# A change to a kernel

A Trainium2 kernel in Tile for eight cores. Each change is traced through the code before it is run; then its result is given, and at the end why.

## The inputs

From the reference program:

~~~python
kernel_name = 'mk_seq_postln_d1_jaxref_r4_25c299'
_drawn_inputs = setup_float32
def setup_float32(seed: int=0):
    np.random.seed(seed)
    _w = jnp.asarray
    def _L0_attn_setup():
        import jax, jax.numpy as jnp
        import numpy as np
        EPS = 1.1920929e-07
        NUM_HEADS = 16
        SOFTCAP = 50.0
        def rms_norm(x):
            return x * jax.lax.rsqrt(jnp.mean(x * x, axis=-1, keepdims=True) + EPS)
        key = jax.random.key(0)
        ks = jax.random.split(key, 5)
        B, S, D = (2, 512, 256)
        x = jax.random.normal(ks[0], (B, S, D), dtype=jnp.float32)
        w_q = jax.random.normal(ks[1], (D, D), dtype=jnp.float32) * 0.02
        w_k = jax.random.normal(ks[2], (D, D), dtype=jnp.float32) * 0.02
        w_v = jax.random.normal(ks[3], (D, D), dtype=jnp.float32) * 0.02
        w_o = jax.random.normal(ks[4], (D, D), dtype=jnp.float32) * 0.02
        return {'x': x, 'w_q': w_q, 'w_k': w_k, 'w_v': w_v, 'w_o': w_o}
    _L0_attn_in = _L0_attn_setup()
    def _L0_ffn_setup():
        import jax, jax.numpy as jnp
        import numpy as np
        EMB = 256
        FF = 4 * EMB
        def _ternary(w):
            scale = jnp.maximum(jnp.mean(jnp.abs(w)), 1e-08)
            w_t = jnp.clip(jnp.round(w / scale), -1.0, 1.0)
            return w + jax.lax.stop_gradient(w_t - w)
        key = jax.random.key(0)
        kx, k1, k2, kb1, kb2 = jax.random.split(key, 5)
        x = jax.random.normal(kx, (4, 512, EMB), dtype=jnp.float32)
        lim1 = 1.0 / np.sqrt(EMB)
        lim2 = 1.0 / np.sqrt(FF)
        W1 = jax.random.uniform(k1, (FF, EMB), jnp.float32, -lim1, lim1)
        b1 = jax.random.uniform(kb1, (FF,), jnp.float32, -lim1, lim1)
        W2 = jax.random.uniform(k2, (EMB, FF), jnp.float32, -lim2, lim2)
        b2 = jax.random.uniform(kb2, (EMB,), jnp.float32, -lim2, lim2)
        return {'x': x, 'W1': W1, 'b1': b1, 'W2': W2, 'b2': b2}
    _L0_ffn_in = _L0_ffn_setup()
    _d = {'L0_attn_x': _L0_attn_in['x'], 'L0_attn_w_q': _L0_attn_in['w_q'], 'L0_attn_w_k': _L0_attn_in['w_k'], 'L0_attn_w_v': _L0_attn_in['w_v'], 'L0_attn_w_o': _L0_attn_in['w_o'], 'L0_ffn_W1': _L0_ffn_in['W1'], 'L0_ffn_b1': _L0_ffn_in['b1'], 'L0_ffn_W2': _L0_ffn_in['W2'], 'L0_ffn_b2': _L0_ffn_in['b2']}
    _x0 = _d['L0_attn_x']
    _d['L0_attn_x'] = jax.random.normal(jax.random.fold_in(jax.random.key(0), 1), (4, 1024, 256), dtype=_x0.dtype)
    del _x0
    return _d
def setup_float32(seed=0):
    import zlib
    import numpy as np
    out = dict(_drawn_inputs(seed))
    spreads = {}
    factors = {'L0_attn_w_q': 5.643,
     'L0_attn_w_k': 5.554,
     'L0_attn_w_v': 4.208,
     'L0_attn_w_o': 4.227,
     'L0_ffn_b1': 23.418,
     'L0_ffn_b2': 64.0}
    for name, (base, spread) in spreads.items():
        noise = np.random.default_rng([zlib.crc32(name.encode()), seed]).standard_normal(out[name].shape)
        drawn = base * np.exp(spread * noise) if base else spread * noise
        out[name] = jnp.asarray(drawn.astype(out[name].dtype))
    for name, factor in factors.items():
        out[name] = (out[name] * factor).astype(out[name].dtype)
    return out
def setup_inputs():
    return {k: jnp.asarray(v).astype(jnp.bfloat16) for k, v in setup_float32(0).items()}
~~~

## The kernel

This version passes the check below.

~~~python
import numpy as np
import ml_dtypes
import concourse.bass as bass
import concourse.tile as tile
from concourse import mybir
from concourse.libnrt import logical_to_physical_core_id, PhysicalAddress
from concourse.replica_groups import get_dma_mask_from_physical
BF = mybir.dt.bfloat16
F32 = mybir.dt.float32
F16 = mybir.dt.float16
ALU = mybir.AluOpType
ACT = mybir.ActivationFunctionType
AX = mybir.AxisListType
S = 1024
D = 256
NQ = 512
EPS_RMS = 1.1920929e-07
EPS_LN = 1e-5
CAP = 50.0
SHIFT = 4.0
FF = 1024
ORDER = (0, 1, 2, 3)
def input_shard_spec():
    return {"L0_attn_x": (("core_a", "core_b"), None, None)}
def _consts():
    p = np.arange(128)
    b16 = (p[:, None] // 16 == p[None, :] // 16) / 16.0
    sel = np.zeros((4, 128, 128))
    for j in range(4):
        for i in range(16):
            for e in range(2):
                sel[e, 32 * j + i, 32 * j + 16 * e + i] = 1
                sel[2 + e, 32 * j + 16 + i, 32 * j + 16 * e + i] = 1
    i = np.arange(32)
    seen = [np.concatenate([2 * i[None, :] + r >= (p % 64)[:, None]] + 2 * [64 + 2 * i[None, :] + r >= p[:, None]], axis=1)
            for r in range(2)]
    par = np.zeros((128, 2))
    par[:, 0] = (p // 16) % 2 == 0
    par[:, 1] = (p // 16) % 2 == 1
    b = np.concatenate([b16, *seen, sel[0], sel[1], sel[2], sel[3]], axis=1)
    return b.astype(ml_dtypes.bfloat16), par.astype(np.float32)
def _plan(t):
    full = []
    for c in range(t):
        for j in range(4):
            bank = []
            for i in range(4):
                e, kb = divmod(4 * c + i, 2 * t)
                bank.append((e, kb, 128 * i, 0, 128, False))
            full.append((j, bank))
    diag = []
    for j in range(4):
        bank = [(e, 2 * t, 64 * e, 64, 64, False) for e in range(2)]
        for u in range(2):
            at, q = 128 + 96 * u, 64 * u
            for e in range(2):
                bank.append((e, 2 * t + u, at, q, 32, True))
            for e in range(2):
                bank.append((e, 2 * t + u, at + 32 + 32 * e, q + 32, 32, False))
        diag.append((j, bank))
    size = 2 if t < 2 else 3
    groups = [(512, full[i:i + size]) for i in range(0, len(full), size)]
    return groups + [(320, diag[0:2]), (320, diag[2:4])]
def kernel(tc, ins, outs):
    nc = tc.nc
    x = ins["L0_attn_x"]
    out = outs[0]
    pid = nc.partition_id()
    par_r = pid % 2
    cb, cp = _consts()
    cb_d = nc.inline_tensor(cb, name="const_b")
    cp_d = nc.inline_tensor(cp, name="const_p")
    from contextlib import ExitStack
    with ExitStack() as ctx, tc.manual_schedule():
        cst = ctx.enter_context(tc.sbuf_pool(name="cst", bufs=1))
        big = ctx.enter_context(tc.sbuf_pool(name="big", bufs=1))
        wk = ctx.enter_context(tc.sbuf_pool(name="wk", bufs=2))
        ident_t = cst.tile([128, 128], BF, name="ident_t")
        warm = cst.tile([128, 512], BF, name="warm")
        eps_r = cst.tile([128, 1], F32, name="eps_r")
        shift = cst.tile([128, 1], F32, name="shift")
        mhalf = cst.tile([128, 1], F32, name="mhalf")
        junk = cst.tile([128, 1], F32, name="junk")
        nc.gpsimd.memset(eps_r[:], EPS_RMS)
        nc.vector.memset(warm[:], 0.0)
        nc.gpsimd.memset(ident_t[:], 1.0)
        nc.gpsimd.affine_select(out=ident_t[:], in_=ident_t[:], pattern=[[-1, 128]], compare_op=ALU.is_equal,
                                fill=0.0, base=0, channel_multiplier=1)
        ident = ident_t[:]
        c_b = cst.tile([128, 832], BF, name="c_b")
        c_p = cst.tile([128, 2], F32, name="c_p")
        b16 = c_b[:, 0:128]
        xb = big.tile([128, 8, D], BF, name="xb")
        xv = x[0].rearrange("(k p) d -> p k d", p=128)
        wq = big.tile([128, 2, D], BF, name="wq")
        wkk = big.tile([128, 2, D], BF, name="wkk")
        wv = big.tile([128, 2, D], BF, name="wv")
        wo = big.tile([128, 2, D], BF, name="wo")
        w1 = big.tile([128, 8, D], BF, name="w1")
        w2 = big.tile([128, 2, FF], BF, name="w2")
        xq = big.tile([128, 4, D], BF, name="xq")
        nc.sync.dma_start(out=xb[:, 0:4, :], in_=xv[:, 0:4, :])
        nc.scalar.dma_start(out=wkk[:], in_=ins["L0_attn_w_k"].rearrange("(t p) d -> p t d", p=128))
        nc.sync.dma_start(out=xb[:, 4:8, :], in_=xv[:, 4:8, :])
        nc.scalar.dma_start(out=wq[:], in_=ins["L0_attn_w_q"].rearrange("(t p) d -> p t d", p=128))
        nc.sync.dma_start(out=c_b[:], in_=cb_d[:])
        nc.sync.dma_start(out=c_p[:], in_=cp_d[:])
        nc.sync.dma_start(out=wv[:], in_=ins["L0_attn_w_v"].rearrange("(t p) d -> p t d", p=128))
        nc.sync.dma_start(out=xq[:].unsqueeze(2), in_=x[0].rearrange("(t p two) d -> p t two d", p=128, two=2)[:, :, bass.ds(par_r, 1), :])
        nc.sync.dma_start(out=wo[:], in_=ins["L0_attn_w_o"].rearrange("(t p) d -> p t d", p=128))
        nc.sync.dma_start(out=w1[:], in_=ins["L0_ffn_W1"].rearrange("(t p) d -> p t d", p=128))
        nc.sync.dma_start(out=w2[:], in_=ins["L0_ffn_W2"].rearrange("(t p) f -> p t f", p=128))
        nc.scalar.activation(out=junk[:], in_=eps_r[:], func=ACT.Abs_reciprocal_sqrt)
        b1 = cst.tile([128, FF], BF, name="b1")
        b1c = cst.tile([8, 128], BF, name="b1c")
        b1T = cst.tile([128, 8], F32, name="b1T")
        b2 = cst.tile([128, D], BF, name="b2")
        ones_f = cst.tile([128, 128], F32, name="ones_f")
        ones_r = cst.tile([128, 256], BF, name="ones_r")
        vaug = big.tile([128, 8, 16, 32], BF, name="vaug")
        vlow = big.tile([128, 8, 16, 32], BF, name="vlow")
        nc.gpsimd.memset(shift[:], -SHIFT)
        nc.gpsimd.memset(mhalf[:], -0.5)
        nc.gpsimd.memset(vaug[:, :, :, 16:32], 1.0)
        nc.gpsimd.memset(vlow[:], 0.0)
        nc.vector.memset(ones_f[:], 1.0)
        nc.vector.memset(ones_r[:], 1.0)
        nc.vector.memset(b1[:], 0.0)
        nc.sync.dma_start(out=b1[0:1, :], in_=ins["L0_ffn_b1"].rearrange("(o f) -> o f", o=1))
        nc.sync.dma_start(out=b1c[:], in_=ins["L0_ffn_b1"].rearrange("(t p) -> t p", p=128))
        nc.sync.dma_start(out=b2[:], in_=ins["L0_ffn_b2"].rearrange("(o f) -> o f", o=1).to_broadcast([128, D]))
        recv = [big.tile([128, 8, D], BF, name=f"recv{t}") for t in range(4)]
        nc.gpsimd.memset(recv[ORDER[-1]][:], 0.0)
        cc = ctx.enter_context(tc.collective(
            replica_groups=[list(range(8))], shared_outs=[r[:] for r in recv], sems=4))
        xT = big.tile([128, 2, S], BF, name="xT")
        wqT = big.tile([128, 2, D], BF, name="wqT")
        wkT = big.tile([128, 2, D], BF, name="wkT")
        wvT = big.tile([128, 2, D], BF, name="wvT")
        woT = big.tile([128, 2, D], BF, name="woT")
        kT = big.tile([128, 2, S], BF, name="kT")
        qf = big.tile([128, 2, NQ], BF, name="qf")
        qx = [big.tile([128, 2, NQ], BF, name=f"qx{e}") for e in range(2)]
        kz = big.tile([128, 2, 8, 128], BF, name="kz")
        msk = cst.tile([128, 96], BF, name="msk")
        with tc.psum_pool(name="pro", bufs=1) as pro, tc.sbuf_pool(name="prow", bufs=3) as prow:
            def bank(dt, cols, tag="bank", bufs=6):
                return pro.tile([128, cols], dt, name=tag, tag=tag, bufs=bufs)
            def transpose_w(w, wT, tag="bank", bufs=6):
                ps = bank(BF, 1024, tag, bufs)
                for t in range(2):
                    for kt in range(2):
                        nc.tensor.transpose(ps[:, kt * 256 + t * 128: kt * 256 + t * 128 + 128],
                                            w[:, t, kt * 128:(kt + 1) * 128], ident)
                nc.vector.tensor_copy(out=wT[:], in_=ps[:, 0:512].rearrange("p (k d) -> p k d", k=2))
            def transpose_x(half):
                ps = bank(BF, 1024)
                for kt in range(2):
                    for bk in range(4):
                        nc.tensor.transpose(ps[:, kt * 512 + bk * 128:kt * 512 + (bk + 1) * 128],
                                            xb[:, half * 4 + bk, kt * 128:(kt + 1) * 128], ident)
                nc.vector.tensor_copy(out=xT[:, 0, half * 512:(half + 1) * 512], in_=ps[:, 0:512])
                if half == 0:
                    nc.scalar.copy(out=xT[:, 1, half * 512:(half + 1) * 512], in_=ps[:, 512:1024])
                else:
                    nc.vector.tensor_copy(out=xT[:, 1, half * 512:(half + 1) * 512], in_=ps[:, 512:1024])
            wps = bank(F32, 512)
            for _ in range(7):
                nc.tensor.matmul(wps[:], warm[:, 0:128], warm[:], start=True, stop=True)
            transpose_w(wkk, wkT)
            transpose_x(0)
            xTq = xT[:].rearrange("p k (i two) -> p k i two", two=2)
            def project(u):
                kind, T, half, n = u["kind"], u["T"], u["half"], u["n"]
                ps = u["ps"] = bank(F32, 512, u["tag"], u["bufs"])
                for kt in range(2):
                    if kind == "k":
                        rhs = xT[:, kt, half * 512:(half + 1) * 512]
                        w = wkT
                    else:
                        rhs = xTq[:, kt, half * 256:(half + 1) * 256, bass.ds(par_r, 1)].rearrange("p i o -> p (i o)")
                        w = wqT
                    nc.tensor.matmul(ps[:, 0:n], w[:, kt, T * 128:(T + 1) * 128], rhs, start=kt == 0, stop=kt == 1)
                sq = u["sq"] = prow.tile([128, 512], BF, name="sq")
                nc.scalar.activation(out=sq[:, 0:n], in_=ps[:, 0:n], func=ACT.Square)
            def norm(u):
                kind, T, half, n, ps = u["kind"], u["T"], u["half"], u["n"], u["ps"]
                ms = bank(F32, 512, u["tag"], u["bufs"])
                nc.tensor.matmul(ms[:, 0:n], b16, u["sq"][:, 0:n], start=True, stop=True)
                rs = prow.tile([128, 512], F32, name="rs")
                nc.scalar.activation(out=rs[:, 0:n], in_=ms[:, 0:n], func=ACT.Abs_reciprocal_sqrt, bias=eps_r[:])
                dst = kT if kind == "k" else qf
                dst = dst[:, T, half * n:(half + 1) * n]
                nc.vector.tensor_tensor(out=dst, in0=ps[:, 0:n], in1=rs[:, 0:n], op=ALU.mult)
                if kind == "k":
                    eng = nc.vector if (T, half) == (0, 0) else nc.gpsimd
                    low = dst.rearrange("p (k c) -> p k c", c=128)[:, :, 0:64]
                    for e in range(2):
                        eng.tensor_scalar(out=kz[:, T, 4 * half:4 * half + 4, 64 * e:64 * e + 64], in0=low,
                                          scalar1=c_p[:, e:e + 1], scalar2=None, op0=ALU.mult)
                else:
                    for e in range(2):
                        nc.vector.tensor_scalar(out=qx[e][:, T, half * n:(half + 1) * n], in0=dst,
                                                scalar1=c_p[:, e:e + 1], scalar2=None, op0=ALU.mult)
            units = [dict(kind=k, T=T, half=h, n=n, tag="bank", bufs=6)
                     for h in range(2) for T in range(2) for k, n in (("k", 512), ("q", 256))]
            for u in units[-1:]:
                u.update(tag="late", bufs=2)
            project(units[0])
            transpose_w(wq, wqT)
            transpose_x(1)
            project(units[1])
            norm(units[0])
            nc.vector.tensor_copy(
                out=msk[:].unsqueeze(1),
                in_=c_b[:, 128:320].rearrange("p (two i) -> p two i", two=2)[:, bass.ds(par_r, 1), :])
            for i in range(2, len(units)):
                project(units[i])
                norm(units[i - 1])
                if i == 4:
                    transpose_w(wv, wvT)
            norm(units[-1])
        psum = ctx.enter_context(tc.psum_pool(name="ps", bufs=1, reuse_waits="tile"))
        nc.scalar.activation(out=junk[:], in_=eps_r[:], func=ACT.Tanh)
        w1T = big.tile([128, 2, FF], BF, name="w1T")
        w2T = big.tile([128, 8, D], BF, name="w2T")
        def values(kb2):
            ps = psum.tile([128, 512], F32, name="v", tag="m")
            for u in range(2):
                kb = kb2 * 2 + u
                for kt in range(2):
                    nc.tensor.matmul(ps[:, u * 256:(u + 1) * 256], xT[:, kt, kb * 128:(kb + 1) * 128],
                                     wvT[:, kt, :], start=kt == 0, stop=kt == 1)
            nc.vector.tensor_copy(out=vaug[:, kb2 * 2:kb2 * 2 + 2, :, 0:16],
                                  in_=ps[:].rearrange("p (u h i) -> p u h i", u=2, h=16))
            for e in range(2):
                nc.gpsimd.tensor_copy(
                    out=vlow[64 * e:64 * e + 64, 2 * kb2:2 * kb2 + 2].rearrange("p k (h e) i -> p k h e i", e=2)[:, :, :, e, :],
                    in_=vaug[0:64, 2 * kb2:2 * kb2 + 2].rearrange("p k (h e) i -> p k h e i", e=2)[:, :, :, e, :])
        def wo_weights():
            ps = psum.tile([128, 1024], BF, name="m", tag="m")
            for t in range(2):
                for kt in range(2):
                    nc.tensor.transpose(ps[:, kt * 256 + t * 128: kt * 256 + t * 128 + 128],
                                        wo[:, t, kt * 128:(kt + 1) * 128], ident)
            nc.tensor.transpose(ps[:, 512:520], b1c[:], ident[0:8, 0:8])
            nc.vector.tensor_copy(out=woT[:], in_=ps[:, 0:512].rearrange("p (k d) -> p k d", k=2))
            nc.vector.tensor_copy(out=b1T[:], in_=ps[:, 512:520])
        def ternary(w, nm):
            flat = w[:].rearrange("p a b -> p (a b)")
            sums = cst.tile([128, 4], F32, name=f"sum{nm}")
            tot = cst.tile([128, 1], F32, name=f"tot{nm}")
            thr = cst.tile([128, 3], F32, name=f"thr{nm}")
            tn = big.tile([128, 2048], BF, name=f"tn{nm}")
            def absolute(pc):
                nc.vector.tensor_reduce(out=sums[:, pc:pc + 1], in_=flat[:, pc * 512:(pc + 1) * 512], axis=AX.X, op=ALU.add,
                                        apply_absolute_value=True)
            def total():
                nc.vector.tensor_reduce(out=tot[:], in_=sums[:], axis=AX.X, op=ALU.add)
            def threshold():
                pt = psum.tile([128, 512], F32, name="m", tag="m")
                nc.tensor.matmul(pt[:, 0:1], ones_f[:], tot[:], start=True, stop=True)
                nc.vector.tensor_scalar(out=thr[:, 0:1], in0=pt[:, 0:1], scalar1=1.0 / (FF * D), scalar2=1e-8, op0=ALU.mult, op1=ALU.max)
                nc.vector.tensor_scalar(out=thr[:, 1:2], in0=thr[:, 0:1], scalar1=0.5, scalar2=None, op0=ALU.mult)
                nc.vector.tensor_scalar(out=thr[:, 2:3], in0=thr[:, 0:1], scalar1=-0.5, scalar2=None, op0=ALU.mult)
            def cut(pc):
                sl = slice(pc * 512, (pc + 1) * 512)
                neg = wk.tile([128, 512], BF, name="neg")
                nc.vector.tensor_scalar(out=neg[:], in0=flat[:, sl], scalar1=thr[:, 2:3], scalar2=None, op0=ALU.is_lt)
                nc.vector.scalar_tensor_tensor(out=tn[:, sl], in0=flat[:, sl], scalar=thr[:, 1:2], in1=neg[:],
                                               op0=ALU.is_gt, op1=ALU.subtract)
            return tn, [lambda: (absolute(0), absolute(1)), lambda: (absolute(2), absolute(3), total()), threshold,
                        lambda: (cut(0), cut(1)), lambda: (cut(2), cut(3))]
        def w1_transpose(t1, kt):
            t1v = t1[:].rearrange("p (t d) -> p t d", t=8)
            ps = psum.tile([128, 1024], BF, name="m", tag="m")
            for ft in range(8):
                nc.tensor.transpose(ps[:, ft * 128:(ft + 1) * 128], t1v[:, ft, kt * 128:(kt + 1) * 128], ident)
            nc.vector.tensor_copy(out=w1T[:, kt, :], in_=ps[:])
        def w2_transpose(t2, f4):
            t2v = t2[:].rearrange("p (t f) -> p t f", t=2)
            ps = psum.tile([128, 1024], BF, name="m", tag="m")
            for u in range(4):
                for ot in range(2):
                    nc.tensor.transpose(ps[:, u * 256 + ot * 128:u * 256 + ot * 128 + 128],
                                        t2v[:, ot, (f4 * 4 + u) * 128:(f4 * 4 + u + 1) * 128], ident)
            nc.vector.tensor_copy(out=w2T[:, f4 * 4:(f4 + 1) * 4, :], in_=ps[:].rearrange("p (u d) -> p u d", u=4))
        selv = c_b[:, 320:832].rearrange("p (s m) -> p s m", s=4)
        class Tile:
            pass
        def make_tile(t):
            c = Tile()
            c.t = t
            c.plan = _plan(t)
            c.acc = [None, None]
            c.evs = [None, None]
            c.total = sum(len(bank) for _, g in c.plan for _, bank in g)
            c.left = [c.total, c.total]
            c.seen = set()
            c.yT = wk.tile([128, 2, 128], BF, name="yT", bufs=4)
            c.zT = wk.tile([128, 2, 128], BF, name="zT", bufs=4)
            c.h = wk.tile([128, 8, 128], F32, name="h", bufs=3) if t != ORDER[-1] else None
            c.hT = wk.tile([128, 8, 128], BF, name="hT", bufs=4)
            return c
        class Pair:
            pass
        def scores(pr):
            pr.sc = []
            for c, T, cols, grp in pr.items:
                sc = psum.tile([128, 3, 512], F32, name="sc", tag="sc", bufs=2)
                for i in range(len(grp[0][1])):
                    for b, (j, bank) in enumerate(grp):
                        e, kb, col, q0, w, shared = bank[i]
                        q0 += 128 * c.t
                        if shared and e:
                            continue
                        keys = kz[32 * j:32 * j + 32, T, kb, :] if shared else kT[32 * j:32 * j + 32, T, kb * 128:(kb + 1) * 128]
                        rhs = qf if shared else qx[e]
                        nc.tensor.matmul(sc[:, b, col:col + w], keys, rhs[32 * j:32 * j + 32, T, q0:q0 + w], start=True, stop=True)
                pr.sc.append(sc)
        def tanhs(pr):
            pr.th = wk.tile([128, 3072], F16, name="th", bufs=3)
            at = 0
            pr.spans = []
            for (c, T, cols, grp), sc in zip(pr.items, pr.sc):
                n = cols * len(grp)
                nc.scalar.activation(out=pr.th[:, at:at + n].rearrange("p (b w) -> p b w", w=cols),
                                     in_=sc[:, 0:len(grp), 0:cols], func=ACT.Tanh, scale=1.0 / (4.0 * CAP))
                pr.spans.append(at)
                at += n
            pr.size = at
        def exps(pr):
            pr.pt = wk.tile([128, 3072], BF, name="pt", bufs=3)
            nc.scalar.activation(out=pr.pt[:, 0:pr.size], in_=pr.th[:, 0:pr.size], func=ACT.Exp, scale=CAP, bias=shift[:])
        def masks(pr):
            for (c, T, cols, grp), at in zip(pr.items, pr.spans):
                if cols == 320:
                    view = pr.pt[:, at:at + cols * len(grp)].rearrange("p (b w) -> p b w", w=cols)
                    v = view[:, :, 128:320].rearrange("p b (u w) -> p b u w", u=2)
                    nc.vector.tensor_tensor(out=v, in0=v, op=ALU.mult,
                                            in1=msk[:].unsqueeze(1).unsqueeze(1).to_broadcast([128, len(grp), 2, 96]))
        def pv(pr):
            for (c, T, cols, grp), at in zip(pr.items, pr.spans):
                view = pr.pt[:, at:at + cols * len(grp)].rearrange("p (b w) -> p b w", w=cols)
                if c.acc[T] is None:
                    c.acc[T] = psum.tile([128, 2, 256], F32, name="acc", tag="acc")
                acc = c.acc[T]
                for i in range(len(grp[0][1])):
                    for b, (j, bank) in enumerate(grp):
                        e, kb, col, q0, w, shared = bank[i]
                        h = 8 * T + 2 * j + e
                        c.left[T] -= 1
                        first = (T, j) not in c.seen
                        c.seen.add((T, j))
                        val = vlow if shared else vaug
                        nc.tensor.matmul(acc[32 * j:32 * j + 32, e, q0:q0 + w], val[:, kb, h, :],
                                         view[:, b, col:col + w], start=first, stop=c.left[T] < 4,
                                         skip_group_check=True)
                if c.left[T] == 0:
                    ev = c.evs[T] = wk.tile([128, 2, 128], BF, name="ev", bufs=3)
                    nc.vector.tensor_copy(out=ev[:], in_=acc[:, :, 0:128])
                    tasks.append((normalize, c, T))
                    if T == 1:
                        tasks.append((attn_out, c))
                        tasks.append((normed_rows, c))
                        if c.h is not None:
                            later.append((hidden, c, 0))
                            later.append((hidden, c, 4))
        def normalize(c, T):
            ev = c.evs[T]
            yl = psum.tile([128, 2, 128], F32, name="m", tag="m")
            for k in (1, 0):
                for e in range(2):
                    nc.tensor.matmul(yl[:, k, :], selv[:, 2 * k + e, :], ev[:, e, :], start=e == 0, stop=e == 1)
            rl = wk.tile([128, 128], F32, name="rl")
            nc.vector.reciprocal(out=rl[:], in_=yl[:, 1, :])
            nc.vector.tensor_tensor(out=c.yT[:, T, :], in0=yl[:, 0, :], in1=rl[:], op=ALU.mult)
        def statistics(src):
            st = wk.tile([128, 6], F32, name="st", bufs=4)
            mv = wk.tile([128, 2], F32, name="mv", bufs=4)
            ve = wk.tile([128, 1], F32, name="ve", bufs=4)
            rstd = wk.tile([128, 1], F32, name="rstd", bufs=4)
            nc.vector.bn_stats(out=st[:], in_=src)
            nc.vector.bn_aggr(out=mv[:], in_=st[:])
            nc.gpsimd.tensor_scalar(out=ve[:], in0=mv[:, 1:2], scalar1=EPS_LN, scalar2=None, op0=ALU.add)
            nc.gpsimd.tensor_tensor(out=rstd[:], in0=ve[:], in1=mhalf[:], op=ALU.pow)
            return mv, rstd
        def attn_out(c):
            wops = psum.tile([128, 512], F32, name="m", tag="m")
            for J in range(2):
                nc.tensor.matmul(wops[:, 0:256], c.yT[:, J, :], woT[:, J, :], start=J == 0, stop=J == 1)
            c.r = wk.tile([128, 256], F32, name="r", bufs=3)
            nc.vector.tensor_tensor(out=c.r[:], in0=wops[:, 0:256], in1=xq[:, c.t, :], op=ALU.add)
            c.st = statistics(c.r[:])
        def normed_rows(c):
            mv, rstd = c.st
            zb = wk.tile([128, 256], BF, name="zb", bufs=3)
            nc.vector.tensor_scalar(out=zb[:], in0=c.r[:], scalar1=mv[:, 0:1], scalar2=rstd[:], op0=ALU.subtract, op1=ALU.mult)
            tp = psum.tile([128, 1024], BF, name="m", tag="m")
            for kt in range(2):
                nc.tensor.transpose(tp[:, kt * 128:(kt + 1) * 128], zb[:, kt * 128:(kt + 1) * 128], ident)
            c.z = wk.tile([128, 256], F32, name="z", bufs=4)
            nc.vector.tensor_scalar(out=c.z[:], in0=c.r[:], scalar1=mv[:, 0:1], scalar2=rstd[:], op0=ALU.subtract, op1=ALU.mult)
            nc.vector.tensor_copy(out=c.zT[:], in_=tp[:, 0:256].rearrange("p (k q) -> p k q", k=2))
            nc.gpsimd.tensor_tensor(out=c.z[:], in0=c.z[:], in1=b2[:], op=ALU.add)
        def bias(hp, f):
            for u in range(4):
                nc.tensor.matmul(hp[:, u, :], b1[:, (f + u) * 128:(f + u + 1) * 128], ones_r[:, 0:128], start=u == 0, stop=False,
                                 skip_group_check=True)
        def up(hp, c, f, biased=False):
            for u in range(4):
                for kt in range(2):
                    nc.tensor.matmul(hp[:, u, :], w1T[:, kt, (f + u) * 128:(f + u + 1) * 128], c.zT[:, kt, :],
                                     start=kt == 0 and not biased, stop=kt == 1, skip_group_check=biased)
        def hidden(c, f):
            hp = psum.tile([128, 4, 128], F32, name="m", tag="m")
            up(hp, c, f)
            nc.vector.tensor_tensor(out=c.h[:, f:f + 4, :], in0=hp[:], in1=b1T[:, f:f + 4].unsqueeze(2).to_broadcast([128, 4, 128]),
                                    op=ALU.add)
        def down(fp, c, f):
            for ft in range(f, f + 4):
                nc.tensor.matmul(fp, c.hT[:, ft, :], w2T[:, ft, :], start=ft == 0, stop=ft == 7)
        def residual(fp, c):
            c.r2 = wk.tile([128, 256], F32, name="r2", bufs=3)
            nc.vector.tensor_tensor(out=c.r2[:], in0=fp, in1=c.z[:], op=ALU.add)
            c.st2 = statistics(c.r2[:])
        def result(c):
            mv, rstd = c.st2
            c.ob = big.tile([128, D], BF, name=f"ob{c.t}")
            nc.vector.tensor_scalar(out=c.ob[:], in0=c.r2[:], scalar1=mv[:, 0:1], scalar2=rstd[:], op0=ALU.subtract, op1=ALU.mult)
        def store(tl):
            ov = out[:, 256 * tl:256 * (tl + 1), :].rearrange("b (p two) d -> p b (two d)", two=2)
            nc.sync.dma_start(out=ov, in_=recv[tl][:].rearrange("p (b two) d -> p b (two d)", two=2))
        def ship(c):
            slot = c.t
            inc = cc.remote_dma_broadcast_einops(recv[slot][:], c.ob[:], remote_sem=cc.sems[slot], repeat="R p f -> S p R f")
            cc.wait_inc(cc.sems[slot], inc, acquire=[recv[slot][:]])
            store(slot)
        def ship_root(c):
            slot = c.t
            for arm in tc.SwitchCoreId([mybir.EngineType.Pool], n=256):
                rank = arm.logical % 8
                root = logical_to_physical_core_id(arm.logical - rank, arm.node_id_4, trn_type="TRN2")
                pa = PhysicalAddress.from_phys(root, node_id=arm.node_id_4)
                mask = get_dma_mask_from_physical(int(arm) % 128, root)
                use = [e for e in range(16) if mask >> e & 1][:8]
                cc.remote_dma(recv[slot][:, rank, :], c.ob[:], remote_sem=cc.sems[slot], pid=pa.pnc,
                              routing_id=pa.rid, dma_engine_mask=sum(1 << e for e in use))
                if rank == 0:
                    cc.wait_inc(cc.sems[slot], 64, acquire=[recv[slot][:]])
        t1, tasks1 = ternary(w1, "1")
        t2, tasks2 = ternary(w2, "2")
        tasks = [(values, 1), (values, 2), (values, 3), (wo_weights,)]
        later = [(f,) for f in tasks1] + [(w1_transpose, t1, 0), (w1_transpose, t1, 1)] \
            + [(f,) for f in tasks2] + [(w2_transpose, t2, 0), (w2_transpose, t2, 1)]
        def run(*queues):
            for q in queues:
                if q:
                    f, *a = q.pop(0)
                    f(*a)
                    return
        tiles = [make_tile(t) for t in ORDER]
        pairs = []
        for c in tiles:
            mine = [(c, T, cols, grp) for T in range(2) for cols, grp in c.plan]
            for i in range(0, len(mine), 2):
                pr = Pair()
                pr.items = mine[i:i + 2]
                pairs.append(pr)
        scores(pairs[0])
        tanhs(pairs[0])
        scores(pairs[1])
        values(0)
        last = len(pairs) - 1
        for i, pr in enumerate(pairs):
            if i < last:
                tanhs(pairs[i + 1])
            exps(pr)
            if i + 2 <= last:
                scores(pairs[i + 2])
            if i < last:
                run(tasks, later)
            masks(pr)
            pv(pr)
            if i < last:
                run(later, tasks)
        ca, cb, cd, cz = tiles
        while later:
            run(later)
        for c in (ca, cb, cd):
            nc.scalar.activation(out=c.hT[:], in_=c.h[:], func=ACT.Gelu)
        fps = psum.tile([128, 3, 512], F32, name="sc", tag="sc", bufs=2)
        hps = psum.tile([128, 3, 512], F32, name="sc", tag="sc", bufs=2)
        fp = [hps[:, 2, 0:256]] + [fps[:, k, 0:256] for k in range(3)]
        hp = [hps[:, k, :].rearrange("p (u q) -> p u q", u=4) for k in range(2)]
        for f in range(2):
            bias(hp[f], 4 * f)
        while tasks[0][0] is not attn_out:
            run(tasks)
        run(tasks)
        down(fp[1], ca, 0)
        down(fp[1], ca, 4)
        run(tasks)
        assert not tasks
        residual(fp[1], ca)
        for f in range(2):
            up(hp[f], cz, 4 * f, biased=True)
            nc.scalar.activation(out=cz.hT[:, 4 * f:4 * f + 4, :], in_=hp[f], func=ACT.Gelu)
        result(ca)
        ship(ca)
        down(fp[2], cb, 0)
        down(fp[2], cb, 4)
        residual(fp[2], cb)
        down(fp[0], cz, 0)
        down(fp[0], cz, 4)
        down(fp[3], cd, 0)
        down(fp[3], cd, 4)
        result(cb)
        ship(cb)
        residual(fp[0], cz)
        residual(fp[3], cd)
        result(cz)
        result(cd)
        ship(cd)
        ship_root(cz)
        store(cz.t)
~~~

## The check

Each version is built for the chip and then run in the instruction-level simulator with its race detector on. The run must end, and the outputs must be finite and agree with the reference within bounds. A version can fail by a data race, a semaphore race, a deadlock, NaN or inf, wrong values, a read of memory that it has not written, or a refusal by the build. The simulator fills memory that was never written with NaN and refuses most reads of bytes that still belong to an earlier tile. Tile gives a tile its slot at its first write; tiles of one tag take their slots in the order in which the code first writes them, while other ready work may be reordered; a deadlock over slots is found when the kernel is built.

## Change 1, to the kernel above

~~~diff
--- before.py
+++ after.py
@@ -484,6 +484,8 @@
             pv(pr)
             if i < last:
                 run(later, tasks)
+                if i >= 6:
+                    run(later, tasks)
         ca, cb, cd, cz = tiles
         while later:
             run(later)
~~~

### Trace

1. The diff has one hunk. In the main pair loop, for `i < last`, it adds `if i >= 6: run(later, tasks)` after the existing `run(later, tasks)`. It adds no buffer, shape or semaphore. It changes when queued closures are emitted: ternary steps, `w2_transpose`, `hidden`, and, once `later` is empty, the contents of `tasks`. These touch tag "m" in PSUM, `w1T`, `w2T`, `c.zT`, `c.h`, `c.yT` and `c.r`.

2. Loop length. `_plan` gives t=0 two groups, t=1 2+2, t=2 3+2 (8 banks in threes), t=3 4+2. Doubled for T and halved into pairs, that is 2, 4, 5 and 6 pairs: 17 in all, so `last` is 16. Tile 0 owns i=0..1, tile 1 i=2..5, tile 2 i=6..10, tile 3 i=11..16. For tile 2, T=0 has five groups and ends in pair 8; T=1 ends in pair 10.

3. Queue contents. `tasks` starts with `values` 1, 2, 3 and `wo_weights`. `later` starts with 5+2+5+2 = 14 entries. When T reaches zero, `pv` appends `normalize`; at T=1 it also appends `attn_out` and `normed_rows` to `tasks` and, if `c.h` is not None (tiles 0 to 2), two `hidden` entries to `later`. The two queues have no dependency check between them: `run` pops whatever is first.

4. First trips, unchanged by the diff. i=0: `values` 1, one later entry, 13 left. i=1: `values` 2; tile 0 adds two `hidden`; 12+2 remain. i=2: `values` 3, 11+2. i=3: `wo_weights`, 10+2. i=4: normalize(0,0), 9+2. i=5: normalize(0,1); tile 1 adds two; 8+4 remain. `tasks` is now attn_out 0, normed_rows 0, normalize(1,0), normalize(1,1), attn_out 1, normed_rows 1.

5. Middle trips, with two pops each. i=6: attn_out 0, 6+4 left. i=7: normed_rows 0, 4+4. i=8: normalize(1,0); `pv` adds normalize(2,0); 2+4. i=9: normalize(1,1), 0+4. Are the ternary and transpose closures harmed by the faster pace? `later` stays FIFO, so `threshold` precedes `cut`, `cut` precedes the transposes, and these precede every `hidden`. That order survives.

6. i=10: attn_out 1; `pv` ends tile 2 and appends normalize(2,1), attn_out 2, normed_rows 2 and two `hidden`. The pops are hidden(tile 0, 0) and hidden(tile 0, 4). Is tile 0's `zT` written? normed_rows 0 ran at i=7 and holds `nc.vector.tensor_copy(out=c.zT[:]`, so these reads are covered. i=11: normed_rows 1 runs first, then both `hidden` of tile 1 pop, covered with no trip to spare.

7. i=12: `run(tasks, later)` takes normalize(2,0). `later` holds only hidden(tile 2, 0) and hidden(tile 2, 4). The existing pop and the added one emit both. Has tile 2's `c.zT` a writer yet? `tasks` still holds normalize(2,1), attn_out 2 and normed_rows 2. The only write of `zT` is inside normed_rows, so none has been emitted for this tile.

8. Thus `up(hp, c, f)` emits a matmul whose moving operand is `c.zT[:, kt, :]` of a tile that has no earlier write. `zT` has `bufs=4` with one tile per `make_tile`, so no earlier tile's data occupies its slot to stand in, and no memset touches it. Tile derives an edge from earlier accesses in code order; a write emitted later becomes a write-after-read, not a supply. No schedule can put the data there first.

9. Comparison with one pop per trip: from 8+4 after i=5, `later` falls to 0+6 after i=13. hidden(tile 0) then runs at i=14 and 15, and the rest in `while later`, after normed_rows 2 at i=15. The old pace leaves exactly that room, so the count agrees with the passing code.

10. Remaining places. From i=13 `later` is empty and the pops drain `tasks`: normalize(2,1), attn_out 2, normed_rows 2, in order. i=14 takes normalize(3,0). `pv` at i=16 adds normalize(3,1), attn_out 3, normed_rows 3, so the tail's `while tasks[0][0] is not attn_out` and `assert not tasks` still hold. PSUM tag "m" use is still allocate, fill and evacuate within each closure, so no slot cycle arises.

11. Weighing. The one fault is certain on every schedule: at i=12 hidden for tile 2 reads a `zT` that has never been written. NaN in `c.h` would follow only if the read were let through. The forecast is a read of unwritten memory, met before any output comparison.

Verdict before the run: it reads memory that it has not written, or goes out of bounds (chance of passing: 3 in 100).

### Result

The version read memory that it had not written, or went out of bounds.

~~~text
concourse.bass_interp.WorkerFailure: Worker process crashed during simulation: 1 (exit code 1), 2 (exit code 1), 3 (exit code 1), 4 (exit code 1), 5 (exit code 1), 6 (exit code 1), 7 (exit code 1), 8 (exit code 1)
Worker 1 raised RuntimeError: Attempt to read data for sbuf tensor zT_357 (id: 80) accessed memory that's uninitialized
(The other workers' errors are in this exception's `raised`, and on stderr.)
~~~

## Trying a fix

Steps 7 and 8 found this fault. The message's sbuf tensor `zT_357` is likely the `c.zT` of tile 2, read by `up` at i=12. A repair must emit `normed_rows` first; letting the added pop take `tasks` first advances that writer and keeps the second pop.

~~~diff
--- before.py
+++ after.py
@@ -486,5 +486,5 @@
                 run(later, tasks)
                 if i >= 6:
-                    run(later, tasks)
+                    run(tasks, later)
         ca, cb, cd, cz = tiles
         while later:
~~~

Recounted, `normed_rows` runs at i=6, 8 and 11 for tiles 0, 1 and 2. The last weight transpose pops at i=11, and `hidden` runs from i=12 to i=14, each after its `zT` writer. `normalize` of tile 3's first half pops at i=13, so the tail finds the order it expects. No buffer is added, and every `ev` reader comes before its slot is reused. The remaining risk is a dependence between closures that this count missed. Chance of passing: 93 in 100.

The patched version passed the check.

The pass confirms that every `hidden` now follows its tile's `normed_rows`, though the patched version was not run on a chip. The patch cures the fault. The added pop now takes `later` only when `tasks` is empty, so the 14 weight entries are gone after i=11 instead of i=9. `run` still checks no inputs: `pv` queues `hidden` early, and the order rests on the count of pops.

## Why change 1 failed

A read needs a write emitted earlier, because Tile derives its dependencies from accesses in code order. `run` does not enforce this. Before the change, one pop per trip left tile 2's `hidden` for `while later`, after its `normed_rows` at i=15. On a chip the values would be wrong too (not run): by the code, tile 2's hidden rows would come from stale bytes.

The trace in hindsight. The forecast was right. Steps 7 and 8 decided it, and both hold. The recount agrees: 17 pairs, 8+4 entries left after i=5, 0+4 after i=9, and at one pop per trip 0+6 after i=13. The message settles that the checker stops at a `zT` read; it leaves the tile unnamed, so tile 2 rests on the count. The failing run reached the simulator, which bears out the build side of step 10: a slot deadlock or a failed `assert not tasks` would have stopped the build. The patched version passed with the second pop kept and only its queue order swapped, which fits the count.

To carry over. When a change alters how fast hand-kept work queues are drained, replay both queues trip by trip and check that each consumer popped has its producer already emitted, since nothing in `run` enforces it.
